# A change to a kernel

A Trainium2 kernel in raw Bass. Each change is traced through the code before it is run; then its result is given, and at the end why.

## The inputs

From the reference program:

~~~python
kernel_name = 'mk_sandwich_d1_jaxref_r4_b998a3'
~~~

The reference program's inputs, by name, type and shape:

~~~text
L0_attn_x: float32 [2, 2048, 256]
L0_attn_in_proj_W: float32 [2048, 256]
L0_attn_in_proj_b: float32 [2048]
L0_attn_conv_w: float32 [512, 4]
L0_attn_conv_b: float32 [512]
L0_attn_dyn_W: float32 [96, 512]
L0_attn_dyn_b: float32 [96]
L0_attn_dt_c: float32 [32]
L0_attn_selB_W: float32 [64, 512]
L0_attn_selC_W: float32 [64, 512]
L0_attn_seldt_W: float32 [32, 512]
L0_attn_beta_W: float32 [32, 512]
L0_attn_beta_b: float32 [32]
L0_attn_rg_W: float32 [32, 512]
L0_attn_rg_b: float32 [32]
L0_attn_ug_W: float32 [32, 512]
L0_attn_ug_b: float32 [32]
L0_attn_Q_W: float32 [1024, 512]
L0_attn_out_W: float32 [256, 512]
L0_attn_D: float32 [512]
L0_attn_rms_w: float32 [256]
L0_attn_gn_w: float32 [512]
L0_attn_gn_b: float32 [512]
L0_ffn_Wr: float32 [256, 8]
L0_ffn_W1: float32 [8, 256, 1024]
L0_ffn_b1: float32 [8, 1024]
L0_ffn_W2: float32 [8, 1024, 256]
L0_ffn_b2: float32 [8, 256]
~~~

## The kernel

This version passes the check below. Parts that the changes do not touch are left out, as marked.

~~~python
from contextlib import ExitStack
import concourse.bass as bass
from concourse import mybir
F32 = mybir.dt.float32
U32 = mybir.dt.uint32
ALU = mybir.AluOpType
ACT = mybir.ActivationFunctionType
AX = mybir.AxisListType
P = 128
B, S, DM, DI, H, HD = 2, 2048, 256, 512, 32, 16
L = S // P
KM, KI = DM // P, DI // P
NCH = S // 512
NSM = 11
E, FF = 8, 1024
FT = FF // P
# ... lines 17 to 20 left out
def build(nc, x, wv, wz, wk, wq, wsm, wo, cols, bk_row, bsm_row, dtc_row, rope, ident_d, group_d,
          wr, w1, b1, w2, b2, out):
    with ExitStack() as ctx:
        def sb(name, shape, dt=F32):
            return ctx.enter_context(nc.sbuf_tensor(name, shape, dt))
        def sem(name):
            return ctx.enter_context(nc.semaphore(name))
        kap = sb("kap", [P, L * 1024])
        uT = sb("uT", [P, KI * S])
        xnT = sb("xnT", [P, KM, S])
# ... lines 31 to 33 left out
        wo_s = sb("wo_s", [P, KI, DM])
        coef = sb("coef", [P, 11 * 512])
        work = sb("work", [P, 7680])
        col = sb("col", [P, NCOL])
        bk_s = sb("bk_s", [1, 2 * DI])
        bsm_s = sb("bsm_s", [P, NSM * H])
        dtc_s = sb("dtc_s", [P, H])
# ... lines 41 to 43 left out
        endf = sb("endf", [P, 12 * H])
        small = sb("small", [P, 576])
        wr_s = sb("wr_s", [P, KM, E])
        idx = sb("idx", [1, 8], U32)
        ps = ctx.enter_context(nc.psum_tensor("ps", [P, 8, 512], F32))
# ... lines 49 to 62 stand in the diff
        w1_s = uT[:, 0:4096].rearrange("p (e k n) -> p e k n", e=2, k=KM)
        w2_s = uT[:, 4096:8192].rearrange("p (e f n) -> p e f n", e=2, f=FT)
        cf = coef[:].rearrange("p (q j h) -> p q j h", q=11, j=L)
        G_, H_, RHO, CV, CVS = 0, 4, 8, 9, 10
        r_tok = kap4[:, :, 1, 0:DM]
        x1_tok = kap4[:, :, 0, 0:DM]
        PSt = work[:, 0:3072].rearrange("p (a c n) -> p a c n", a=2, c=3)
        tmp = work[:, 3072:7680]
        mt = work[:, 0:3072].rearrange("p (c o g i) -> p c o g i", o=2, g=KI, i=3)
        st6 = small[:, 0:96].rearrange("p (j s) -> p j s", s=6)
        mv = small[:, 96:128].rearrange("p (j s) -> p j s", s=2)
        mean1, rs1 = small[:, 128:144], small[:, 144:160]
        t0, t1, t2 = small[:, 160:176], small[:, 176:192], small[:, 192:208]
        gst6 = small[:, 208:304].rearrange("p (g n s) -> p g n s", g=KI, n=NCH)
        gmv = small[:, 304:312].rearrange("p (g s) -> p g s", s=2)
        gq = small[:, 312:320].rearrange("p (g s) -> p g s", s=2)
        gA, gB, gt = small[:, 320:324], small[:, 324:328], small[:, 328:332]
# ... lines 80 to 82 left out
        lg, mx8, wrow, wbc = small[0:1, 376:384], small[0:1, 384:392], small[0:1, 392:396], small[:, 396:398]
        eps5, eps6 = small[:, 398:399], small[:, 399:400]
# ... lines 85 to 87 left out
        rs2, m2 = small[:, 480:496], small[:, 496:512]
        one_c = small[:, 512:513]
        x_loaded = sem("x_loaded")
        xr_loaded = sem("xr_loaded")
# ... lines 92 to 98 stand in the diff
        v_ready = sem("v_ready")
        v_done = sem("v_done")
        conv_done = sem("conv_done")
        u_ready = sem("u_ready")
        sm_ready = sem("sm_ready")
# ... lines 104 to 109 stand in the diff
        kq_ready = sem("kq_ready")
        kq_used = sem("kq_used")
# ... lines 112 to 116 left out
        scan_done = sem("scan_done")
# ... lines 118 to 128 left out
        o_used = sem("o_used")
        x2_ready = sem("x2_ready")
        x2t_ready = sem("x2t_ready")
# ... lines 132 to 138 stand in the diff
        h_ready = sem("h_ready")
        h_done = sem("h_done")
        f_ready = sem("f_ready")
        f_used = sem("f_used")
        out_ready = sem("out_ready")
        consts_loaded = sem("consts_loaded")
        const_ready = sem("const_ready")
        vec_chain = sem("vec_chain")
        act_chain = sem("act_chain")
        def ybuf(j):
            return tmp[:, 4096:4608] if j % 2 else work[:, 2560:3072]
        def szb(i):
            return work[:, (i % 2) * 512:(i % 2 + 1) * 512]
        def y2(n):
            return work[:, 2048 + (n % 2) * 2048:2048 + (n % 2 + 1) * 2048].rearrange("p (g t) -> p g t", g=KI)
        def hbuf(i):
            return work[:, (i % 4) * 512:(i % 4 + 1) * 512]
        def HS(n):
            return work[:, n * 512:(n + 1) * 512].rearrange("p (j h) -> p j h", j=L)
        block = ctx.enter_context(nc.Block())
        @block.sync
        def _(sp):
            def load(dst, src):
# ... lines 162 to 169 stand in the diff
                sp.dma_start(wv_s, wv.rearrange("(k p) n -> p k n", p=P)).then_inc(wa_loaded, 16)
                sp.dma_start(wsm_s, wsm.rearrange("(k p) n -> p k n", p=P)).then_inc(wa_loaded, 16)
            load_x(0)
            load(ident[:], ident_d[:])
            load(col[:], cols[:])
            load_wa(0)
            load(wk_s[:], wk.rearrange("(k p) i n -> p k i n", p=P))
            load(bk_s[:], bk_row[:])
            load(bsm_s[:], bsm_row.to_broadcast([P, NSM * H]))
            load(dtc_s[:], dtc_row.to_broadcast([P, H]))
            load(wz_s[:], wz.rearrange("(k p) n -> p k n", p=P))
            load(wo_s[:], wo.rearrange("(k p) n -> p k n", p=P))
            load(wr_s[:], wr.rearrange("(k p) n -> p k n", p=P))
# ... lines 183 to 198 stand in the diff
                                 ).then_inc(ex_loaded, 16)
                    sp.dma_start(w2_s[:, e], w2[bass.ds(ex, 1)].rearrange("e (f p) n -> p (e f) n", p=P)
                                 ).then_inc(ex_loaded, 16)
                    sp.dma_start(b1_s[:, e], b1[bass.ds(ex, 1)].rearrange("e p f -> p (e f)")
# ... lines 203 to 211 stand in the diff
            def normed_x(b):
                for j in range(L):
                    pe.wait_ge(xc_ready, b * L + j + 1)
                    if j >= 2:
                        pe.wait_ge(xt_done, b * L + j - 1)
                    for k in range(KM):
                        t = tr(ps[:, 4 + j % 2, k * P:(k + 1) * P], x_c[:, j, k * P:(k + 1) * P], ident[:])
                    t.then_inc(xt_ready, 1)
            def values(b):
                pe.wait_ge(wa_loaded, b * 32 + 32)
                pe.wait_ge(xt_done, b * L + L)
                for i in range(KI * NCH):
                    g, n = i // NCH, i % NCH
                    if i >= 4:
                        pe.wait_ge(v_done, b * NV + i - 3)
                    for k in range(KM):
                        t = mm(ps[:, i % 4, :], wv_s[:, k, g * P:(g + 1) * P], xnT[:, k, n * 512:(n + 1) * 512],
# ... lines 229 to 239 left out
            def token_u(b, i, j):
                if i >= 2:
                    pe.wait_ge(ut_used, 2 * L * b + i - 1)
                for g in range(KI):
                    t = tr(ps[:, 4 + i % 2, g * P:(g + 1) * P], uT3[:, g, j * P:(j + 1) * P], ident[:])
                t.then_inc(ut_ready, 1)
            def keys(b):
                pe.wait_ge(v_done, b * NV + KI * NCH)
# ... lines 248 to 258 left out
            def turn_ends(b):
                pe.wait_ge(kq_used, 2 * L * b + L)
                pe.wait_ge(ut_used, 2 * L * b + L)
                for o in range(2):
                    pe.wait_ge(end_ready, b * 2 + o + 1)
                    for c in range(3):
                        for g in range(KI):
                            t = tr(ps[:, 3 * o + c, g * P:(g + 1) * P],
                                   tmp[:, 3072 + c * 512 + g * P:3072 + c * 512 + (g + 1) * P], ident[:])
                    t.then_inc(end_turned, 1)
            def turn_starts(b):
                pe.wait_ge(scan_done, b + 1)
                hist = tmp[:, 0:129 * 12].rearrange("p (c g i) -> p i g c", g=KI, i=3)
                for o in range(2):
                    for g in range(KI):
                        t = tr(ps[:, 6 + o, g * P:(g + 1) * P], hist[:, o, g, 0:P], ident[:])
                t.then_inc(start_ready, 1)
            def turn_y(b, j):
                pe.wait_ge(y_ready, b * L + j + 1)
                if j >= 2:
                    pe.wait_ge(yt_done, b * L + j - 1)
                else:
                    pe.wait_ge(start_used, b + 1)
                for g in range(KI):
                    t = tr(ps[:, 6 + j % 2, g * P:(g + 1) * P], ybuf(j)[:, g * P:(g + 1) * P], ident[:])
                t.then_inc(yt_ready, 1)
            def queries(b):
# ... lines 286 to 291 stand in the diff
                        for k in range(KI):
# ... lines 293 to 303 stand in the diff
                pe.wait_ge(gq_ready, b + 1)
                mm(ps[:, 6, 0:8], group[:], gq.rearrange("p g s -> p (g s)"),
                   start=True, stop=True).then_inc(gsum_ready, 1)
            def gates_and_output(b):
                pe.wait_ge(kq_used, 2 * L * b + 2 * L)
                pe.wait_ge(ut_used, 2 * L * b + 2 * L)
                def z(n):
                    for g in range(KI):
# ... lines 312 to 314 left out
                        for k in range(KM):
                            t = mm(ps[:, i % 4, :], wz_s[:, k, g * P:(g + 1) * P],
# ... lines 317 to 319 left out
                for n in range(NCH):
                    if n + 1 < NCH:
                        z(n + 1)
                    pe.wait_ge(y2_ready, b * NV + (n + 1) * KI)
                    for q in range(4):
                        j = 4 * n + q
                        if j >= 2:
                            pe.wait_ge(o_used, b * L + j - 1)
# ... lines 328 to 331 left out
            def turn_x2(b):
                for j in range(L):
                    pe.wait_ge(x2_ready, b * L + j + 1)
# ... lines 335 to 339 left out
            def router(b):
# ... lines 341 to 346 left out
                mm(ps[:, 7, 0:2], onerow[:], wrow[:, 0:2], start=True, stop=True).then_inc(wb_ready, 1)
            def experts(b):
# ... lines 349 to 358 left out
                def down(n, f):
                    i = n * 2 * FT + f
                    pe.wait_ge(h_done, b * NF + i + 1)
                    for q in range(4):
                        if f == 0 and n > 0:
                            pe.wait_ge(f_used, b * L + 4 * (n - 1) + q + 1)
                        t = mm(ps[:, 4 + q, 0:DM], hbuf(i)[:, q * P:(q + 1) * P], w2_s[:, f // FT, f % FT, :],
                               start=(f == 0), stop=(f == 2 * FT - 1))
                        if f == 2 * FT - 1:
                            t.then_inc(f_ready, 1)
# ... lines 369 to 375 left out
            for b in range(B):
                normed_x(b)
# ... lines 378 to 388 left out
        def _(act):
            n_chain = [0]
            af = nc.scalar.activation
            def link(ins):
                n_chain[0] += 1
# ... lines 394 to 404 stand in the diff
                        t = af(xnT[:, k, j * P:(j + 1) * P], ps[:, 4 + j % 2, k * P:(k + 1) * P], ACT.Copy,
                               scale=col[:, C_RMS + k:C_RMS + k + 1])
# ... lines 407 to 413 stand in the diff
                            act.wait_ge(conv_done, b * KI + g - 1)
                        for n in range(NCH):
                            i = g * NCH + n
                            act.wait_ge(v_ready, b * NV + i + 1)
                            af(vbuf[g % 2][:, 3 + 4 * n:7 + 4 * n, :],
                               ps[:, i % 4, :].rearrange("p (j c) -> p j c", c=P),
                               ACT.Identity, bias=col[:, C_BV + g:C_BV + g + 1]).then_inc(v_done, 1)
                    if g >= 1:
                        act.wait_ge(conv_done, b * KI + g)
                        af(uT3[:, g - 1, :], cacc[(g - 1) % 2], ACT.Silu).then_inc(u_ready, 1)
            def heads(b):
                act.wait_ge(hd_vec, b * 5 + 1)
                for t, src in ((HS(0), sall[:, 0]), (HS(1), sall[:, 3]), (sp_t, dtc_s[:])):
                    link(af(t, src, ACT.Abs))
                    link(af(t, t, ACT.Exp, scale=-1.0))
                    af(t, t, ACT.Ln, bias=one_c).then_inc(hd_act, 1)
                af(sall[:, 8:11], sall[:, 8:11], ACT.Sigmoid).then_inc(hd_act, 1)
                act.wait_ge(hd_vec, b * 5 + 2)
                af(HS(4), HS(3), ACT.Abs).then_inc(hd_act, 1)
                act.wait_ge(hd_vec, b * 5 + 3)
                af(HS(9), HS(9), ACT.Ln).then_inc(hd_act, 1)
                act.wait_ge(hd_vec, b * 5 + 4)
                af(HS(9), HS(9), ACT.Tanh, scale=0.5).then_inc(hd_act, 1)
                act.wait_ge(hd_vec, b * 5 + 5)
                af(work[:, 12 * 512:15 * 512], work[:, 9 * 512:12 * 512], ACT.Sqrt).then_inc(hd_act, 1)
            def passes(b):
                act.wait_ge(end_turned, b * 2 + 2)
                for o in range(2):
                    for i in range(3):
                        t = af(mt[:, :, o, :, i].rearrange("p c g -> p g c"),
                               ps[:, 3 * o + i, :].rearrange("p (g c) -> p g c", g=KI), ACT.Copy)
                    t.then_inc(mt_ready, 1)
                for j in range(L):
# ... lines 447 to 453 stand in the diff
                    if i >= 2:
# ... lines 455 to 480 stand in the diff
                heads(b)
                passes(b)
# ... lines 483 to 485 left out
        def _(dve):
            n_chain = [0]
            v = nc.vector
            def link(ins):
# ... lines 490 to 524 stand in the diff
                    V, acc = vbuf[g % 2], cacc[g % 2].rearrange("p (j c) -> p j c", c=P)
                    if g >= 2:
# ... lines 527 to 530 left out
                    link(tsc(acc, V[:, 3:19, :], w(3), col[:, C_CB + g:C_CB + g + 1], MUL, ADD))
                    for k in (2, 1):
                        link(stt(acc, V[:, k:k + L, :], w(k), acc, MUL, ADD))
# ... lines 534 to 539 stand in the diff
                    dve.wait_ge(sm_done, b * L + j + 1)
                tt(HS(2), sall[:, 1], sall[:, 2], ADD).then_inc(hd_vec, 1)
# ... lines 542 to 546 left out
                link(stt(HS(0), sall[:, 0], 0.0, HS(0), MAX, ADD))
                link(stt(HS(1), sall[:, 3], 0.0, HS(1), MAX, ADD))
                link(stt(spc, dtc_s[:], 0.0, sp_t, MAX, ADD))
                dve.wait_ge(hd_act, b * 8 + 4)
                dve.wait_ge(hd_act, b * 8 + 5)
                link(stt(HS(5), HS(4), 1e-4, HS(0), ADD, ADD))
                link(v.reciprocal(HS(5), HS(5)))
                link(tt(HS(5), HS(5), spc.unsqueeze(1).to_broadcast([P, L, H]), MUL))
                link(tt(HS(5), HS(5), HS(1), ADD))
                link(stt(HS(6), HS(5), 0.5, HS(0), MUL, MUL))
                link(stt(HS(7), HS(5), 0.5, HS(3), MUL, MUL))
# ... lines 558 to 567 left out
                tsc(HS(9), HS(9), 1e-19, None, MAX).then_inc(hd_vec, 1)
# ... lines 569 to 579 left out
                tt(HS(9), HS(9), sall[:, 9], MUL).then_inc(hd_vec, 1)
                dve.wait_ge(hd_vec, b * 5 + 4)
                dve.wait_ge(hd_act, b * 8 + 7)
                link(tsc(HS(4), HS(9), -1.0, 1.0, MUL, ADD))
                link(v.reciprocal(HS(4), HS(4)))
                link(stt(HS(9), HS(9), -2.0, HS(4), MUL, MUL))
                tsc(HS(9), HS(9), 1e-6, None, MAX).then_inc(hd_vec, 1)
                dve.wait_ge(hd_vec, b * 5 + 5)
                dve.wait_ge(hd_act, b * 8 + 8)
                vp, rho, sbeta = HS(12), HS(13), HS(14)
                link(v.reciprocal(HS(5), rho))
                link(tt(HS(10), HS(10), HS(5), MUL))
                link(tt(HS(10), HS(10), rho, ADD))
                link(tsc(rho, HS(10), 0.5, None, MUL))
                link(tt(HS(10), rho, HS(5), MUL))
                link(tsc(HS(10), HS(10), -1.0, 2.0, MUL, ADD))
                link(tt(HS(5), HS(5), HS(10), MUL))
                link(v.tensor_copy(cf[:, RHO], rho))
                link(tt(HS(2), vp, sbeta, MUL))
                link(tt(cf[:, CV], HS(2), sall[:, 10], MUL))
# ... lines 600 to 629 stand in the diff
                link(v.tensor_copy(ef[:, 1, 2], Sn[:, L - 1]))
                link(tsc(ef[:, 2, 2], Sn[:, L - 1], -1.0, None, MUL))
                for c in range(2):
                    link(tt(ef[:, :, c], ef[:, :, 2], HS(5)[:, 0:1].to_broadcast([P, 4, H]), MUL))
            def by_head(ap, n):
# ... lines 635 to 644 stand in the diff
                link(v.memset(PSt[:, 1, 1], 1.0))
                X = tmp[:, 0:2048].rearrange("p (a i n) -> p a i n", a=2, i=2)
                g = tmp[:, 2048:3072].rearrange("p (a n) -> p a n", a=2)
                vs = tmp[:, 3072:3584]
                T = tmp[:, 3584:4608].rearrange("p (a n) -> p a n", a=2)
                def key_product(i, c):
                    K = by_head(ps[:, 2 * (i % 2) + c, :], 0).unsqueeze(1).to_broadcast([P, 2, H, HD])
                    dst = T if c else kap4[:, L - 1 - i]
                    return tt(by_head(dst, 1), K, wide(cf[:, G_ + c:G_ + c + 3:2, L - 1 - i]), MUL)
                def P_times_k(i):
                    return tt(X, PSt[:, :, 0:2], kap4[:, L - 1 - i].unsqueeze(1).to_broadcast([P, 2, 2, DI]), MUL)
# ... lines 656 to 659 left out
                link(tt(kap4[:, L - 1], kap4[:, L - 1], T, ADD))
# ... lines 661 to 663 left out
                for i in range(L):
# ... lines 665 to 669 left out
                    tt(by_head(vs, 0), by_head(ps[:, 4 + i % 2, :], 0), wide(cf[:, CVS, j]), MUL).then_inc(ut_used, 1)
                    dve.wait_ge(vec_chain, n_chain[0])
# ... lines 672 to 676 left out
                    dve.wait_ge(vec_chain, n_chain[0])
                    step(tt(PSt[:, :, 0:2], PSt[:, :, 0:2], X, SUB))
                    if i + 1 < L:
                        dve.wait_ge(kq_used, 2 * L * b + i + 2)
                        step(tt(kap4[:, j - 1], kap4[:, j - 1], T, ADD))
                    if i + 2 < L:
                        dve.wait_ge(kq_ready, 2 * L * b + i + 3)
                        step(key_product(i + 2, 0))
                    else:
                        dve.wait_ge(vec_chain, n_chain[0])
                    step(tt(T, g, vs.unsqueeze(1).to_broadcast([P, 2, DI]), MUL))
                    if i + 1 < L:
                        step(P_times_k(i + 1))
                dve.wait_ge(vec_chain, n_chain[0])
                link(tt(PSt[:, :, 2], PSt[:, :, 2], T, ADD))
            def chunk_scan(b):
                ef = endf[:].rearrange("p (o a c h) -> p o a c h", o=2, a=2, c=3)
                X = tmp[:, 0:3072].rearrange("p (a c n) -> p a c n", a=2, c=3)
                M = tmp[:, 3072:4608].rearrange("p (c n) -> p c n", c=3)
                for o in range(2):
                    for a in range(2):
                        link(tt(by_head(X[:, a], 1), by_head(PSt[:, a], 1), wide(ef[:, o, a]), MUL))
                    if o:
                        dve.wait_ge(end_turned, b * 2 + 1)
# ... lines 701 to 719 stand in the diff
                sr = work[:, 1024:2048].rearrange("p (i n) -> p i n", i=2)
                Y = tmp[:, 0:1024].rearrange("p (i n) -> p i n", i=2)
                e, vh = tmp[:, 1024:1536], tmp[:, 1536:2048]
                T0 = tmp[:, 2048:3072].rearrange("p (i n) -> p i n", i=2)
                T1 = tmp[:, 3072:4096].rearrange("p (i n) -> p i n", i=2)
                def value(j):
                    dve.wait_ge(ut_ready, 2 * L * b + L + j + 1)
                    tt(by_head(vh, 0), by_head(ps[:, 4 + j % 2, :], 0), wide(cf[:, CV, j]), MUL).then_inc(ut_used, 1)
                def turned(j, c):
                    return tt(by_head(T1 if c else T0, 1), by_head(st[:, c], 0).unsqueeze(1).to_broadcast([P, 2, H, HD]),
                              wide(cf[:, H_ + c:H_ + c + 3:2, j]), MUL)
                dve.wait_ge(start_ready, b + 1)
                v.tensor_copy(st, ps[:, 6:8, :]).then_inc(start_used, 1)
                value(0)
                dve.wait_ge(start_used, b + 1)
                for j in range(L + 1):
                    rec, outp = j < L, j >= 1
                    k = kap4[:, min(j, L - 1)]
                    if rec:
                        rho = cf[:, RHO, j].unsqueeze(1).unsqueeze(3).to_broadcast([P, 2, H, HD])
                        step(tt(by_head(sr, 1), by_head(st, 1), rho, MUL))
                        dve.wait_ge(ut_used, 2 * L * b + L + j + 1)
                    else:
                        dve.wait_ge(vec_chain, n_chain[0])
                    if outp:
                        step(turned(j - 1, 0))
                    else:
                        dve.wait_ge(vec_chain, n_chain[0])
# ... lines 748 to 751 left out
                    if not (rec and outp):
                        dve.wait_ge(vec_chain, n_chain[0])
# ... lines 754 to 757 left out
                    if not (rec and outp):
                        dve.wait_ge(vec_chain, n_chain[0])
                    if rec:
                        step(tt(e, vh, e, SUB))
                    if outp:
                        dve.wait_ge(kq_ready, 2 * L * b + L + j)
                        tt(T0, T0, ps[:, 2 * ((j - 1) % 2):2 * ((j - 1) % 2) + 2, :], MUL).then_inc(kq_used, 1)
                    dve.wait_ge(vec_chain, n_chain[0])
                    if rec:
                        step(tt(Y, k, e.unsqueeze(1).to_broadcast([P, 2, DI]), MUL))
# ... lines 768 to 772 left out
                    dve.wait_ge(vec_chain, n_chain[0])
                    if rec:
                        step(tt(st, sr, Y, ADD))
# ... lines 776 to 779 left out
                    dve.wait_ge(vec_chain, n_chain[0])
                    if j % 4 == 2 and j > 4:
                        group_stats(b, j // 4 - 1)
                dve.wait_ge(y_ready, b * L + L)
                group_stats(b, NCH - 1)
# ... lines 785 to 792 stand in the diff
                link(tt(gq[:, :, 1], gmv[:, :, 0], gmv[:, :, 0], MUL))
                tt(gq[:, :, 1], gq[:, :, 1], gmv[:, :, 1], ADD).then_inc(gq_ready, 1)
                dve.wait_ge(gq_ready, b + 1)
                dve.wait_ge(gsum_ready, b + 1)
# ... lines 797 to 815 stand in the diff
                    for g in range(KI):
                        i = n * KI + g
                        ty = work[:, 1024 + (i % 2) * 512:1536 + (i % 2) * 512]
                        link(tsc(ty.rearrange("p (j c) -> p j c", c=P), kap4[:, 4 * n:4 * n + 4, 0, g * P:(g + 1) * P], gA[:, g:g + 1], gB[:, g:g + 1], MUL, ADD))
# ... lines 820 to 823 left out
                        stt(y2(n)[:, g, :], uT3[:, g, n * 512:(n + 1) * 512], col[:, C_D + g:C_D + g + 1], ty, MUL, ADD).then_inc(y2_ready, 1)
                        dve.wait_ge(y2_ready, b * NV + i + 1)
# ... lines 826 to 840 stand in the diff
                tsc(pooled, pooled, 1.0 / S, None, MUL).then_inc(pooled_ready, 1)
                dve.wait_ge(pooled_ready, b + 1)
                dve.wait_ge(logit_ready, b + 1)
# ... lines 844 to 852 stand in the diff
                dve.wait_ge(wrow_ready, b + 1)
                dve.wait_ge(wb_ready, b + 1)
                link(v.tensor_copy(wbc, ps[:, 7, 0:2]))
                dve.wait_ge(ex_loaded, b * 128 + 128)
                b2c = coef[:, 4096:4096 + DM]
                link(tsc(b2c, b2c, wbc[:, 0:1], None, MUL))
                link(stt(b2c, coef[:, 4096 + DM:4096 + 2 * DM], wbc[:, 1:2], b2c, MUL, ADD))
                link(tsc(w2_s[:, 0], w2_s[:, 0], wbc[:, 0:1], None, MUL))
                tsc(w2_s[:, 1], w2_s[:, 1], wbc[:, 1:2], None, MUL).then_inc(w2s_ready, 1)
# ... lines 862 to 887 stand in the diff
                chunk_scan(b)
                pass_2(b)
# ... lines 890 to 895 stand in the diff
        return nc.dram_tensor(f"in_{name}", a.shape, F32, kind="ExternalInput").ap()
    args = {name: dram(name, a) for name, a in arrays.items()}
    out = nc.dram_tensor("out", (B, S, DM), F32, kind="ExternalOutput").ap()
    build(nc, **args, out=out)
def kernel(**inputs):
# ... lines 901 to 904 left out
    W, bias = t["a_in_proj_W"], t["a_in_proj_b"]
# ... lines 906 to 914 left out
    bsm = np.concatenate([dynb, np.zeros(5 * H, np.float32), t["a_beta_b"], t["a_rg_b"], t["a_ug_b"]])
# ... lines 916 to 934 left out
~~~

## The check

Each version is built for the chip and then run in the instruction-level simulator with its race detector on. The run must end, and the outputs must be finite and agree with the reference within bounds. A version can fail by a data race, a semaphore race, a deadlock, NaN or inf, wrong values, a read of memory that it has not written, or a refusal by the build. The simulator fills memory that was never written with NaN and refuses most reads of bytes that still belong to an earlier tile.

## Change 1, to the kernel above

~~~diff
--- before.py
+++ after.py
@@ -49,14 +49,12 @@
         kap4 = kap[:].rearrange("p (j i n) -> p j i n", j=L, i=2)
         VB = 19 * P
         vbuf = [kap[:, i * VB:(i + 1) * VB].rearrange("p (j c) -> p j c", c=P) for i in range(2)]
-        cacc = [kap[:, 2 * VB + i * S:2 * VB + (i + 1) * S] for i in range(2)]
+        cacc = [work[:, i * S:(i + 1) * S] for i in range(2)]
         sall = kap[:, 2 * VB + 2 * S:2 * VB + 2 * S + L * NSM * H].rearrange(
             "p (j q h) -> p q j h", j=L, q=NSM)
         sall_j = kap[:, 2 * VB + 2 * S:2 * VB + 2 * S + L * NSM * H].rearrange("p (j n) -> p j n", j=L)
         uT3 = uT[:].rearrange("p (g t) -> p g t", g=KI)
-        x_in = uT[:, 0:L * DM].rearrange("p (j d) -> p j d", j=L)
-        x_c = uT[:, L * DM:2 * L * DM].rearrange("p (j d) -> p j d", j=L)
-        x_re = coef[:, 0:L * DM].rearrange("p (j d) -> p j d", j=L)
+        x_c = coef[:, 0:L * DM].rearrange("p (j d) -> p j d", j=L)
         wv_s = wshare[:, 0:KM * DI].rearrange("p (k n) -> p k n", k=KM)
         wsm_s = wshare[:, KM * DI:KM * DI + KI * NSM * H].rearrange("p (k n) -> p k n", k=KI)
         wq_s = wshare[:, :].rearrange("p (k i n) -> p k i n", k=KI, i=2)
@@ -92,7 +90,8 @@
         wa_loaded = sem("wa_loaded")
         wq_loaded = sem("wq_loaded")
         ex_loaded = sem("ex_loaded")
-        out_stored = sem("out_stored")
+        out_first = sem("out_first")
+        out_last = sem("out_last")
         xc_ready = sem("xc_ready")
         xt_ready = sem("xt_ready")
         xt_done = sem("xt_done")
@@ -104,6 +103,8 @@
         sm_done = sem("sm_done")
         hd_vec = sem("hd_vec")
         hd_act = sem("hd_act")
+        x_asked = sem("x_asked")
+        x_rooted = sem("x_rooted")
         st_vec = sem("st_vec")
         st_act = sem("st_act")
         rope_loaded = sem("rope_loaded")
@@ -132,7 +133,7 @@
         x2t_done = sem("x2t_done")
         pooled_ready = sem("pooled_ready")
         logit_ready = sem("logit_ready")
-        idx_ready = sem("idx_ready")
+        idx_cady = sem("idx_cady")
         wrow_ready = sem("wrow_ready")
         wb_ready = sem("wb_ready")
         w2s_ready = sem("w2s_ready")
@@ -162,8 +163,8 @@
                 sp.dma_start(dst, src).then_inc(consts_loaded, 16)
             def load_x(b):
                 if b > 0:
-                    sp.wait_ge(f_ready, b * L)
-                sp.dma_start(x_in, x[b].rearrange("(c j) d -> c j d", j=L)).then_inc(x_loaded, 16)
+                    sp.wait_ge(x2_ready, b * L)
+                sp.dma_start(x_c, x[b].rearrange("(c j) d -> c j d", j=L)).then_inc(x_loaded, 16)
             def load_wa(b):
                 if b > 0:
                     sp.wait_ge(kq_ready, b * 2 * L)
@@ -183,16 +184,13 @@
             load(group[:], group_d[:])
             for b in range(B):
                 if b > 0:
-                    load_x(b)
-                    load_wa(b)
-                if b > 0:
                     sp.wait_ge(f_ready, b * L)
                 sp.dma_start(HS(14), rope[:]).then_inc(rope_loaded, 16)
                 sp.wait_ge(sm_ready, b * L + L)
                 sp.dma_start(wq_s, wq.rearrange("(k p) i n -> p k i n", p=P)).then_inc(wq_loaded, 16)
                 sp.wait_ge(y_ready, b * L + L)
-                sp.dma_start(x_re, x[b].rearrange("(c j) d -> c j d", j=L)).then_inc(xr_loaded, 16)
-                sp.wait_ge(idx_ready, b + 1)
+                sp.dma_start(x_c, x[b].rearrange("(c j) d -> c j d", j=L)).then_inc(xr_loaded, 16)
+                sp.wait_ge(idx_cady, b + 1)
                 for e in range(2):
                     ex = sp.value_load(idx[0:1, e:e + 1], min_val=0, max_val=E - 1)
                     sp.dma_start(w1_s[:, e], w1[bass.ds(ex, 1)].rearrange("e (k p) n -> p (e k) n", p=P)
@@ -203,9 +201,15 @@
                                  ).then_inc(ex_loaded, 16)
                     sp.dma_start(coef[:, 4096 + e * DM:4096 + (e + 1) * DM],
                                  b2[bass.ds(ex, 1)].to_broadcast([P, DM])).then_inc(ex_loaded, 16)
-                sp.wait_ge(out_ready, b + 1)
-                sp.dma_start(out[b].rearrange("(c j) d -> c j d", j=L), x1_tok).then_inc(out_stored, 16)
-            sp.wait_ge(out_stored, 16 * B)
+                if b + 1 < B:
+                    load_x(b + 1)
+                    load_wa(b + 1)
+                for n in range(NCH):
+                    sp.wait_ge(out_ready, b * NCH + n + 1)
+                    sp.dma_start(out[b].rearrange("(c j) d -> c j d", j=L)[:, 4 * n:4 * n + 4], x1_tok[:, 4 * n:4 * n + 4]
+                                 ).then_inc(out_first if n < 2 else out_last, 16)
+            sp.wait_ge(out_first, 32 * B)
+            sp.wait_ge(out_last, 32 * B)
         @block.tensor
         def _(pe):
             mm, tr = nc.tensor.matmul, nc.tensor.transpose
@@ -286,6 +290,7 @@
                 pe.wait_ge(wq_loaded, b * 16 + 16)
                 pe.wait_ge(mt_ready, b * 2 + 2)
                 for j in range(L):
+                    token_u(b, L + j, j)
                     if j >= 2:
                         pe.wait_ge(kq_used, 2 * L * b + L + j - 1)
                     for c in range(2):
@@ -293,11 +298,11 @@
                             t = mm(ps[:, 2 * (j % 2) + c, :], uT3[:, k, j * P:(j + 1) * P], wq_s[:, k, c, :],
                                    start=(k == 0), stop=(k == KI - 1))
                     t.then_inc(kq_ready, 1)
-                    token_u(b, L + j, j)
                     if j == 0:
                         turn_starts(b)
-                    if j >= 1:
-                        turn_y(b, j - 1)
+                    if j >= 2:
+                        turn_y(b, j - 2)
+                turn_y(b, L - 2)
                 turn_y(b, L - 1)
             def group_sums(b):
                 pe.wait_ge(yt_done, b * L + L)
@@ -394,11 +399,13 @@
                 ins.then_inc(act_chain, 1)
                 act.wait_ge(act_chain, n_chain[0])
             def root(b, k, dst, src, eps):
-                act.wait_ge(st_vec, b * 6 + k)
+                act.wait_ge(st_vec, b * 7 + k)
                 af(dst, src, ACT.Sqrt, bias=eps).then_inc(st_act, 1)
+            def x_roots(b):
+                for k, (src, eps) in enumerate(((mv[:, :, 1], eps5), (t0, eps6))):
+                    act.wait_ge(x_asked, b * 2 + k + 1)
+                    af(t1, src, ACT.Sqrt, bias=eps).then_inc(x_rooted, 1)
             def normed_x(b):
-                root(b, 1, t1, mv[:, :, 1], eps5)
-                root(b, 2, t1, t0, eps6)
                 for j in range(L):
                     act.wait_ge(xt_ready, b * L + j + 1)
                     for k in range(KM):
@@ -407,7 +414,7 @@
                     t.then_inc(xt_done, 1)
             def values_and_u(b):
                 if b > 0:
-                    act.wait_ge(out_stored, 16 * b)
+                    act.wait_ge(out_first, 32 * b)
                 for g in range(KI + 1):
                     if g < KI:
                         if g >= 2:
@@ -447,7 +454,7 @@
                     act.wait_ge(yt_ready, b * L + j + 1)
                     af(kap4[:, j, 0, :], ps[:, 6 + j % 2, :], ACT.Copy).then_inc(yt_done, 1)
             def gates_and_norms(b):
-                root(b, 3, gt, gt, eps5)
+                root(b, 1, gt, gt, eps5)
                 for i in range(KI * NCH):
                     g = i % KI
                     act.wait_ge(z_ready, b * NV + i + 1)
@@ -455,26 +462,33 @@
                         act.wait_ge(y2_ready, b * NV + i - 1)
                     af(szb(i), ps[:, i % 4, :], ACT.Silu, bias=col[:, C_BZ + g:C_BZ + g + 1]
                        ).then_inc(sz_ready, 1)
-                root(b, 4, t1, mv[:, :, 1], eps5)
-                root(b, 5, t1, mv[:, :, 1], eps5)
+                root(b, 2, t1, mv[:, :, 1], eps5)
+                root(b, 3, t1, mv[:, :, 1], eps5)
                 for j in range(L):
                     act.wait_ge(x2t_ready, b * L + j + 1)
                     for k in range(KM):
                         t = af(xnT[:, k, j * P:(j + 1) * P], ps[:, 6 + j % 2, k * P:(k + 1) * P], ACT.Identity,
                                accum_out=pool_j[:, k, j:j + 1])
                     t.then_inc(x2t_done, 1)
+            def chunk_root(b, n):
+                root(b, 4 + n, t1[:, 4 * n:4 * n + 4], mv[:, 4 * n:4 * n + 4, 1], eps5)
             def experts(b):
-                act.wait_ge(idx_ready, b + 1)
+                act.wait_ge(idx_cady, b + 1)
                 af(wrow[:, 2:3], wrow[:, 3:4], ACT.Exp).then_inc(st_act, 1)
+                if b + 1 < B:
+                    x_roots(b + 1)
                 act.wait_ge(ex_loaded, b * 128 + 128)
                 for i in range(NCH * 2 * FT):
                     f = i % (2 * FT)
                     act.wait_ge(h_ready, b * NF + i + 1)
                     af(hbuf(i), ps[:, i % 4, :], ACT.Gelu, bias=b1_s[:, f // FT, f % FT:f % FT + 1]
                        ).then_inc(h_done, 1)
-                root(b, 6, t1, mv[:, :, 1], eps5)
+                    if i >= 2 * FT and f == 5:
+                        chunk_root(b, i // (2 * FT) - 1)
+                chunk_root(b, NCH - 1)
             act.wait_ge(consts_loaded, 16 * 10)
             act.wait_ge(const_ready, 1)
+            x_roots(0)
             for b in range(B):
                 normed_x(b)
                 values_and_u(b)
@@ -490,35 +504,42 @@
                 n_chain[0] += 1
                 ins.then_inc(vec_chain, 1)
                 dve.wait_ge(vec_chain, n_chain[0])
+            def step(ins):
+                n_chain[0] += 1
+                ins.then_inc(vec_chain, 1)
+                dve.wait_ge(vec_chain, n_chain[0] - 1)
             tt, tsc = v.tensor_tensor, v.tensor_scalar
             def stt(o, a, s1, c, op0, op1):
                 return v.scalar_tensor_tensor(out=o, in0=a, scalar=s1, in1=c, op0=op0, op1=op1)
             MUL, ADD, SUB, MAX = ALU.mult, ALU.add, ALU.subtract, ALU.max
-            def stats(j, src):
-                link(v.bn_stats(st6[:, j, :], src))
-                link(v.bn_aggr(mv[:, j, :], st6[:, j, :]))
+            def stats(js, src):
+                for j in js:
+                    step(v.bn_stats(st6[:, j, :], src[:, j, :]))
+                dve.wait_ge(vec_chain, n_chain[0])
+                for j in js:
+                    step(v.bn_aggr(mv[:, j, :], st6[:, j, :]))
+                dve.wait_ge(vec_chain, n_chain[0])
             def inverse_std(b, k):
                 v.tensor_copy(m2, mv[:, :, 0]).then_inc(st_vec, 1)
-                dve.wait_ge(st_vec, b * 6 + (k if k < 6 else 6))
-                dve.wait_ge(st_act, b * 7 + k)
+                dve.wait_ge(st_vec, b * 7 + k)
+                dve.wait_ge(st_act, b * 8 + k)
                 link(v.reciprocal(rs2, t1))
             def normed_x(b):
                 dve.wait_ge(x_loaded, b * 16 + 16)
-                for j in range(L):
-                    stats(j, x_in[:, j, :])
-                v.tensor_copy(mean1, mv[:, :, 0]).then_inc(st_vec, 1)
-                dve.wait_ge(st_vec, b * 6 + 1)
-                dve.wait_ge(st_act, b * 7 + 1)
+                stats(range(L), x_c)
+                v.tensor_copy(mean1, mv[:, :, 0]).then_inc(x_asked, 1)
+                dve.wait_ge(x_asked, b * 2 + 1)
+                dve.wait_ge(x_rooted, b * 2 + 1)
                 link(v.reciprocal(rs1, t1))
                 link(tt(t0, rs1, rs1, MUL))
-                tt(t0, t0, mv[:, :, 1], MUL).then_inc(st_vec, 1)
-                dve.wait_ge(st_vec, b * 6 + 2)
-                dve.wait_ge(st_act, b * 7 + 2)
+                tt(t0, t0, mv[:, :, 1], MUL).then_inc(x_asked, 1)
+                dve.wait_ge(x_asked, b * 2 + 2)
+                dve.wait_ge(x_rooted, b * 2 + 2)
                 link(v.reciprocal(t2, t1))
                 link(tt(t2, t2, rs1, MUL))
                 for j in range(L):
-                    tsc(x_c[:, j, :], x_in[:, j, :], mean1[:, j:j + 1], t2[:, j:j + 1], SUB, MUL).then_inc(xc_ready, 1)
-                    dve.wait_ge(xc_ready, b * L + j + 1)
+                    tsc(x_c[:, j, :], x_c[:, j, :], mean1[:, j:j + 1], t2[:, j:j + 1], SUB, MUL).then_inc(xc_ready, 1)
+                dve.wait_ge(xc_ready, b * L + L)
             def convolution(b):
                 for g in range(KI):
                     dve.wait_ge(v_done, b * NV + (g + 1) * NCH)
@@ -534,6 +555,8 @@
                     stt(acc, V[:, 0:L, :], w(0), acc, MUL, ADD).then_inc(conv_done, 1)
                     dve.wait_ge(conv_done, b * KI + g + 1)
             def heads(b):
+                if b > 0:
+                    dve.wait_ge(out_last, 32 * b)
                 for j in range(L):
                     dve.wait_ge(sm_ready, b * L + j + 1)
                     tt(sall_j[:, j, :], ps[:, 6 + j % 2, 0:NSM * H], bsm_s[:], ADD).then_inc(sm_done, 1)
@@ -600,30 +623,31 @@
                 link(tt(HS(0), HS(0), HS(5), MUL))
                 link(tt(HS(1), HS(1), HS(5), MUL))
                 link(v.tensor_copy(work[:, 3072:3584 + 512].rearrange("p (q j h) -> p q j h", q=2, j=L)[:, :, 0], work[:, 0:1024].rearrange("p (q j h) -> p q j h", q=2, j=L)[:, :, 0]))
+                turn = work[:, 3072:4096].rearrange("p (q j h) -> p q j h", q=2, j=L)
+                prod = work[:, 1024:1088].rearrange("p (q h) -> p q h", q=2)
+                link(v.memset(HS(8)[:, L - 1], 1.0))
                 for j in range(1, L):
-                    o = work[:, 3072:4096].rearrange("p (q j h) -> p q j h", q=2, j=L)
-                    prod = work[:, 1024:1088].rearrange("p (q h) -> p q h", q=2)
-                    link(tt(prod, o[:, :, j - 1], HS(0)[:, j:j + 1].to_broadcast([P, 2, H]), MUL))
-                    link(tt(HS(3)[:, 0], o[:, 1, j - 1], HS(1)[:, j], MUL))
-                    link(tt(HS(3)[:, 1], o[:, 0, j - 1], HS(1)[:, j], MUL))
-                    link(tt(o[:, 0, j], prod[:, 0], HS(3)[:, 0], SUB))
-                    link(tt(o[:, 1, j], prod[:, 1], HS(3)[:, 1], ADD))
+                    step(tt(prod, turn[:, :, j - 1], HS(0)[:, j:j + 1].to_broadcast([P, 2, H]), MUL))
+                    step(tt(HS(3)[:, 0], turn[:, 1, j - 1], HS(1)[:, j], MUL))
+                    step(tt(HS(3)[:, 1], turn[:, 0, j - 1], HS(1)[:, j], MUL))
+                    step(tt(turn[:, 0, j], prod[:, 0], HS(3)[:, 0], SUB))
+                    step(tt(turn[:, 1, j], prod[:, 1], HS(3)[:, 1], ADD))
+                    step(tt(HS(8)[:, L - 1 - j], HS(8)[:, L - j], rho[:, L - j], MUL))
+                dve.wait_ge(vec_chain, n_chain[0])
                 C, Sn = HS(6), HS(7)
-                link(v.memset(HS(8)[:, L - 1], 1.0))
-                for j in range(L - 1, 0, -1):
-                    link(tt(HS(8)[:, j - 1], HS(8)[:, j], rho[:, j], MUL))
                 link(tt(cf[:, CVS], cf[:, CV], HS(8), MUL))
-                link(tt(HS(5)[:, 0], HS(8)[:, 0], rho[:, 0], MUL))
-                link(tt(HS(2), sbeta, sall[:, 4], MUL))
-                link(tt(HS(3), sbeta, sall[:, 5], MUL))
-                link(tt(cf[:, G_ + 0], C, HS(2), MUL))
-                link(stt(cf[:, G_ + 1], Sn, -1.0, HS(3), MUL, MUL))
-                link(tt(cf[:, G_ + 2], Sn, HS(2), MUL))
-                link(tt(cf[:, G_ + 3], C, HS(3), MUL))
-                link(tt(cf[:, H_ + 0], C, sall[:, 6], MUL))
-                link(tt(cf[:, H_ + 1], Sn, sall[:, 6], MUL))
-                link(stt(cf[:, H_ + 2], Sn, -1.0, sall[:, 7], MUL, MUL))
-                link(tt(cf[:, H_ + 3], C, sall[:, 7], MUL))
+                step(tt(HS(5)[:, 0], HS(8)[:, 0], rho[:, 0], MUL))
+                step(tt(HS(2), sbeta, sall[:, 4], MUL))
+                step(tt(HS(3), sbeta, sall[:, 5], MUL))
+                step(tt(cf[:, G_ + 0], C, HS(2), MUL))
+                step(stt(cf[:, G_ + 1], Sn, -1.0, HS(3), MUL, MUL))
+                step(tt(cf[:, G_ + 2], Sn, HS(2), MUL))
+                step(tt(cf[:, G_ + 3], C, HS(3), MUL))
+                step(tt(cf[:, H_ + 0], C, sall[:, 6], MUL))
+                step(tt(cf[:, H_ + 1], Sn, sall[:, 6], MUL))
+                step(stt(cf[:, H_ + 2], Sn, -1.0, sall[:, 7], MUL, MUL))
+                step(tt(cf[:, H_ + 3], C, sall[:, 7], MUL))
+                dve.wait_ge(vec_chain, n_chain[0])
                 ef = endf[:].rearrange("p (q c h) -> p q c h", q=4, c=3)
                 link(v.tensor_copy(ef[:, 0, 2], C[:, L - 1]))
                 link(v.tensor_copy(ef[:, 3, 2], C[:, L - 1]))
@@ -635,10 +659,6 @@
                 return ap.rearrange("p i (h d) -> p i h d", h=H) if n else ap.rearrange("p (h d) -> p h d", h=H)
             def wide(ap):
                 return ap.unsqueeze(len(ap.shape)).to_broadcast([*ap.shape, HD])
-            def step(ins):
-                n_chain[0] += 1
-                ins.then_inc(vec_chain, 1)
-                dve.wait_ge(vec_chain, n_chain[0] - 1)
             def pass_1(b):
                 link(v.memset(work[:, 0:3072], 0.0))
                 link(v.memset(PSt[:, 0, 0], 1.0))
@@ -701,19 +721,41 @@
                     tt(M, X[:, 0], X[:, 1], ADD).then_inc(end_ready, 1)
                     dve.wait_ge(end_ready, b * 2 + o + 1)
                 hist = tmp[:, 0:129 * 12].rearrange("p (c g i) -> p c g i", g=KI, i=3)
+                flat = tmp[:, 0:129 * 12].rearrange("p (c n) -> p c n", n=12)
                 prod = tmp[:, 1600:1624].rearrange("p (q o g i) -> p q o g i", q=2, o=2, g=2)
+                maps2 = tmp[:, 1664:3200].rearrange("p (c o g i) -> p c o g i", o=2, g=KI, i=3)
+                maps4 = tmp[:, 3200:3968].rearrange("p (c o g i) -> p c o g i", o=2, g=KI, i=3)
                 link(v.memset(hist, 1.0))
                 link(v.memset(hist[:, 0, :, 0:2], 0.0))
                 dve.wait_ge(mt_ready, b * 2 + 2)
-                for c in range(P - 1):
+                for src, dst, n in ((mt, maps2, P // 2), (maps2, maps4, P // 4)):
+                    X = [coef[:, a * 1024:a * 1024 + n * 12].rearrange("p (c g i) -> p c g i", g=KI, i=3)
+                         for a in range(2)]
+                    for o in range(2):
+                        for a in range(2):
+                            step(tt(X[a], src[:, 1::2, o, :, a:a + 1].to_broadcast([P, n, KI, 3]), src[:, 0::2, a], MUL))
+                        dve.wait_ge(vec_chain, n_chain[0])
+                        link(tt(dst[:, :, o], X[0], X[1], ADD))
+                        link(tt(dst[:, :, o, :, 2], dst[:, :, o, :, 2], src[:, 1::2, o, :, 2], ADD))
+                for c in range(P // 4 - 1):
                     for q in range(2):
-                        step(tt(prod[:, q], mt[:, c, :, 2 * q:2 * q + 2],
-                                hist[:, c, 2 * q:2 * q + 2].unsqueeze(1).to_broadcast([P, 2, 2, 3]), MUL))
+                        step(tt(prod[:, q], maps4[:, c, :, 2 * q:2 * q + 2],
+                                hist[:, 4 * c, 2 * q:2 * q + 2].unsqueeze(1).to_broadcast([P, 2, 2, 3]), MUL))
                     for q in range(2):
-                        step(v.tensor_reduce(hist[:, c + 1, 2 * q:2 * q + 2, 0:2].rearrange("p g o -> p o g"),
+                        step(v.tensor_reduce(hist[:, 4 * c + 4, 2 * q:2 * q + 2, 0:2].rearrange("p g o -> p o g"),
                                              prod[:, q], AX.X, ADD))
                 dve.wait_ge(vec_chain, n_chain[0])
-                v.tensor_copy(hist[:, 0, :, 2], hist[:, 1, :, 2]).then_inc(scan_done, 1)
+                for src, d, n in ((maps2, 2, P // 4), (mt, 1, P // 2)):
+                    X = coef[:, 0:n * 24].rearrange("p (c o n) -> p c o n", c=n, o=2)
+                    for o in range(2):
+                        step(tt(X[:, :, o], src[:, 0::2, o].rearrange("p c g i -> p c (g i)"),
+                                flat[:, 0:P:2 * d], MUL))
+                    dve.wait_ge(vec_chain, n_chain[0])
+                    for o in range(2):
+                        step(v.tensor_reduce(hist[:, d:P:2 * d, :, o], X[:, :, o].rearrange("p c (g i) -> p c g i", i=3),
+                                             AX.X, ADD))
+                    dve.wait_ge(vec_chain, n_chain[0])
+                v.tensor_copy(hist[:, P, :, 2], hist[:, 0, :, 2]).then_inc(scan_done, 1)
                 dve.wait_ge(scan_done, b + 1)
             def pass_2(b):
                 st = work[:, 0:1024].rearrange("p (i n) -> p i n", i=2)
@@ -785,8 +827,9 @@
             def group_stats(b, n):
                 dve.wait_ge(yt_done, b * L + 4 * n + 4)
                 for g in range(KI):
-                    link(v.bn_stats(gst6[:, g, n, :], kap4[:, 4 * n:4 * n + 4, 0, g * P:(g + 1) * P]))
+                    step(v.bn_stats(gst6[:, g, n, :], kap4[:, 4 * n:4 * n + 4, 0, g * P:(g + 1) * P]))
             def group_norm(b):
+                dve.wait_ge(vec_chain, n_chain[0])
                 for g in range(KI):
                     link(v.bn_aggr(gmv[:, g, :], gst6[:, g].rearrange("p n s -> p (n s)")))
                 link(v.tensor_copy(gq[:, :, 0], gmv[:, :, 0]))
@@ -797,19 +840,22 @@
                 link(v.tensor_copy(gsb, ps[:, 6, 0:8].rearrange("p (g s) -> p g s", s=2)))
                 link(tt(gt, gsb[:, :, 0], gsb[:, :, 0], MUL))
                 tt(gt, gsb[:, :, 1], gt, SUB).then_inc(st_vec, 1)
-                dve.wait_ge(st_vec, b * 6 + 3)
-                dve.wait_ge(st_act, b * 7 + 3)
+                dve.wait_ge(st_vec, b * 7 + 1)
+                dve.wait_ge(st_act, b * 8 + 1)
                 link(v.reciprocal(gA, gt))
                 link(tt(gA, gA, col[:, C_GW:C_GW + KI], MUL))
                 link(tt(gB, gsb[:, :, 0], gA, MUL))
                 link(tt(gB, col[:, C_GB:C_GB + KI], gB, SUB))
             def residual(b, n):
-                for j in range(4 * n, 4 * n + 4):
-                    link(tsc(r_tok[:, j], x_re[:, j], mean1[:, j:j + 1], rs1[:, j:j + 1], SUB, MUL))
+                js = range(4 * n, 4 * n + 4)
+                for j in js:
+                    step(tsc(r_tok[:, j], x_c[:, j], mean1[:, j:j + 1], rs1[:, j:j + 1], SUB, MUL))
+                dve.wait_ge(vec_chain, n_chain[0])
+                for j in js:
                     dve.wait_ge(o_ready, b * L + j + 1)
                     tt(r_tok[:, j], r_tok[:, j], ps[:, 4 + j % 2, 0:DM], ADD).then_inc(o_used, 1)
-                    dve.wait_ge(o_used, b * L + j + 1)
-                    stats(j, r_tok[:, j])
+                dve.wait_ge(o_used, b * L + 4 * n + 4)
+                stats(js, r_tok)
             def gates_and_norms(b):
                 dve.wait_ge(xr_loaded, b * 16 + 16)
                 for n in range(NCH):
@@ -826,15 +872,16 @@
                     if n >= 1:
                         residual(b, n - 1)
                 residual(b, NCH - 1)
-                inverse_std(b, 4)
-                for j in range(L):
-                    link(tsc(r_tok[:, j], r_tok[:, j], m2[:, j:j + 1], rs2[:, j:j + 1], SUB, MUL))
-                    link(tt(x1_tok[:, j], r_tok[:, j], x_re[:, j], ADD))
-                    stats(j, x1_tok[:, j])
-                inverse_std(b, 5)
+                inverse_std(b, 2)
+                for j in range(L):
+                    step(tsc(r_tok[:, j], r_tok[:, j], m2[:, j:j + 1], rs2[:, j:j + 1], SUB, MUL))
+                dve.wait_ge(vec_chain, n_chain[0])
+                link(tt(x1_tok, r_tok, x_c, ADD))
+                stats(range(L), x1_tok)
+                inverse_std(b, 3)
                 for j in range(L):
                     tsc(r_tok[:, j], x1_tok[:, j], m2[:, j:j + 1], rs2[:, j:j + 1], SUB, MUL).then_inc(x2_ready, 1)
-                    dve.wait_ge(x2_ready, b * L + j + 1)
+                dve.wait_ge(x2_ready, b * L + L)
             def router(b):
                 dve.wait_ge(x2t_done, b * L + L)
                 link(v.tensor_reduce(pooled, pool_j, AX.X, ADD))
@@ -844,9 +891,9 @@
                 link(v.tensor_copy(lg, ps[0:1, 6, 0:E]))
                 link(v.max(mx8, lg))
                 link(v.max_index(idx[:], mx8, lg))
-                tt(wrow[:, 3:4], mx8[:, 1:2], mx8[:, 0:1], SUB).then_inc(idx_ready, 1)
-                dve.wait_ge(idx_ready, b + 1)
-                dve.wait_ge(st_act, b * 7 + 6)
+                tt(wrow[:, 3:4], mx8[:, 1:2], mx8[:, 0:1], SUB).then_inc(idx_cady, 1)
+                dve.wait_ge(idx_cady, b + 1)
+                dve.wait_ge(st_act, b * 8 + 4)
                 link(tsc(wrow[:, 1:2], wrow[:, 2:3], 1.0, None, ADD))
                 link(v.reciprocal(wrow[:, 0:1], wrow[:, 1:2]))
                 tt(wrow[:, 1:2], wrow[:, 0:1], wrow[:, 2:3], MUL).then_inc(wrow_ready, 1)
@@ -862,26 +909,31 @@
                 dve.wait_ge(w2s_ready, b + 1)
             def experts(b):
                 b2c = coef[:, 4096:4096 + DM]
-                for j in range(L):
-                    dve.wait_ge(f_ready, b * L + j + 1)
-                    tt(r_tok[:, j], ps[:, 4 + j % 4, 0:DM], b2c, ADD).then_inc(f_used, 1)
-                    dve.wait_ge(f_used, b * L + j + 1)
-                    stats(j, r_tok[:, j])
-                inverse_std(b, 7)
-                for j in range(L):
-                    link(tsc(r_tok[:, j], r_tok[:, j], m2[:, j:j + 1], rs2[:, j:j + 1], SUB, MUL))
-                    if j < L - 1:
-                        link(tt(x1_tok[:, j], r_tok[:, j], x1_tok[:, j], ADD))
-                tt(x1_tok[:, L - 1], r_tok[:, L - 1], x1_tok[:, L - 1], ADD).then_inc(out_ready, 1)
-                dve.wait_ge(out_ready, b + 1)
+                for n in range(NCH):
+                    js = range(4 * n, 4 * n + 4)
+                    for j in js:
+                        dve.wait_ge(f_ready, b * L + j + 1)
+                        tt(r_tok[:, j], ps[:, 4 + j % 4, 0:DM], b2c, ADD).then_inc(f_used, 1)
+                    dve.wait_ge(f_used, b * L + 4 * n + 4)
+                    stats(js, r_tok)
+                    cs = slice(4 * n, 4 * n + 4)
+                    v.tensor_copy(m2[:, cs], mv[:, cs, 0]).then_inc(st_vec, 1)
+                    dve.wait_ge(st_vec, b * 7 + 4 + n)
+                    dve.wait_ge(st_act, b * 8 + 5 + n)
+                    link(v.reciprocal(rs2[:, cs], t1[:, cs]))
+                    for j in js:
+                        step(tsc(r_tok[:, j], r_tok[:, j], m2[:, j:j + 1], rs2[:, j:j + 1], SUB, MUL))
+                    dve.wait_ge(vec_chain, n_chain[0])
+                    tt(x1_tok[:, cs], r_tok[:, cs], x1_tok[:, cs], ADD).then_inc(out_ready, 1)
+                dve.wait_ge(out_ready, b * NCH + NCH)
             link(v.memset(eps5, 1e-5))
             link(v.memset(eps6, 1e-6))
             link(v.memset(one_c, 1.0))
             v.memset(onerow[:], 1.0).then_inc(const_ready, 1)
             dve.wait_ge(const_ready, 1)
             dve.wait_ge(consts_loaded, 16 * 10)
+            normed_x(0)
             for b in range(B):
-                normed_x(b)
                 convolution(b)
                 heads(b)
                 pass_1(b)
@@ -890,6 +942,8 @@
                 group_norm(b)
                 gates_and_norms(b)
                 router(b)
+                if b + 1 < B:
+                    normed_x(b + 1)
                 experts(b)
 def program(nc, arrays):
     def dram(name, a):
~~~

### Trace

1. Hunks in order.
- `cacc` moves from `kap` to `work[:, 0:4096]`. `x_in`, `x_c` and `x_re` become one `x_c = coef[:, 0:4096]`.
- `out_stored` splits into `out_first` and `out_last`; `x_asked` and `x_rooted` are new; `idx_ready` is renamed `idx_cady`.
- SP: `load_x` waits on `x2_ready`; the next batch's loads are issued before the output stores, which become four chunks.
- PE: in `queries`, `token_u` moves up and `turn_y` lags by two.
- ACT: `x_roots`, `chunk_root`, root counts of 7 and 8.
- DVE: `step` moves up; `stats` takes groups; `normed_x` works in place; `heads` interleaves two recurrences; `chunk_scan` becomes a tree; `residual` and `experts` are grouped; `normed_x(b + 1)` runs before `experts(b)`.

2. Is `x_c` in `coef` free when loaded? `load_x(1)` waits `x2_ready >= 16`. The last batch 0 read is `tt(x1_tok, r_tok, x_c, ADD)`, linked before any `x2_ready`. The expert bias rows sit at `coef[:, 4096:4608]`, outside 0:4096. `heads(1)` overwrites `x_c` with `cf` only after `v_done`, which follows `values` waiting `xt_done` for all 16, so PE's reads are over. Closed.

3. Does `cacc` in `work` meet other users? In batch 1 the first `acc` write follows DVE's wait for the 16th `f_ready` of batch 0 (count 16), so PE has read every `hbuf`. In `heads`, the first `work` write is `HS(2)` = 1024:1536, after `sm_ready` for all 16 tokens. The small projections contract all of `uT`, hence follow the Silu reads; their waits are in left-out lines 229-239. Rope at 7168:7680 is clear.

4. Output stores. `x1_tok` chunk n occupies `kap` columns 4096n on. `vbuf` spans 0:4864, chunks 0 and 1; ACT waits `out_first >= 32*b`, two stores of 16. `sall` starts at 4864 + 4096 = 8960 and ends at 14592, chunks 2 and 3; DVE waits `out_last >= 32*b`. Both waits ask for the full total, so no partial count passes them.

5. Semaphore counts per batch. `st_vec`: `group_norm` 1, `inverse_std` 2 and 3, chunks 4 to 7: total 7. `st_act`: roots 1 to 3, Exp 4, chunks 5 to 8: total 8. `root(b, 4 + n)` matches `b * 7 + 4 + n`, and DVE waits `b * 8 + 5 + n`. `x_asked` and `x_rooted` reach 2 per batch. They agree.

6. `step` leaves one earlier instruction unfinished at the next issue. In `heads`, j=1: `prod`, `HS(3)[0]`, `HS(3)[1]`, `turn[0]`, `turn[1]`, `HS(8)[14]`. `turn[0]` reads `HS(3)[0]` from two back; `turn[1]` reads `HS(3)[1]` from two back; the next `prod` reads `turn[1]` from two back, with `HS(8)` between. At j=15 it writes `HS(8)[0]` from `HS(8)[1]` and `rho[1]`, as the old loop ended. In the coefficient run, `G_+0` reads `HS(2)` two back and `G_+1` reads `HS(3)` two back. Closed.

7. `chunk_scan`. `maps2` is 64·24 = 1536 columns (1664:3200), `maps4` 768 (3200:3968); `hist` ends at 1548 and `prod` is 1600:1624. `maps4` overlaps `M`, which PE reads; `mt_ready` follows ACT's wait on `end_turned`. `X` in `coef[:, 0:2048]` covers only `G_` rows, dead after `pass_1`. Composition multiplies odd maps by even maps and adds the odd offset in column 2, the right order. The chain c=0..30 writes `hist[4..124]`; fills give 2, 6..126 and then 1, 3..127. The 128 starts PE reads are all written.

8. `queries`: can PE stall? At j=2 `token_u` needs `ut_used` 17 within the batch, from `value(0)`, which follows `turn_starts` issued at j=0. At middle j=8, `turn_y(6)` needs y 7, made in DVE trip 7 from query 6; value 8's transpose was already issued. At the end `turn_y(14)` and `turn_y(15)` follow. The exact place of later `value` calls is left out in 776-779, but token j is now issued before any wait on trip j-1. No cycle shows.

9. ACT in `experts` blocks at i=21 on chunk 0's request. That needs `f_ready` for n=0, hence `h_done` 16, already given. DVE passes `normed_x(1)` through `x_roots(1)`, which ACT runs before the expert loop. No cycle.

10. What did the old position of DVE `normed_x(1)` order? PE's batch 1 starts with `pe.wait_ge(xc_ready, b * L + j + 1)` and then `tr(ps[:, 4 + j % 2, ...])`. Formerly the 17th `xc_ready` came after all of DVE `experts(0)`, so also after the last reads `tt(r_tok[:, j], ps[:, 4 + j % 4, 0:DM], b2c, ADD)`. Now `normed_x(b + 1)` raises `xc_ready` to 32 before `experts(b)` begins.

11. Following the last trip: PE issues `down(3, 15)`, writing banks 4 to 7, with `f_ready` 61 to 64 over four matmuls counted within its loop (in batch terms 13 to 16, since the count is one per token). The figures are corrected here: `L` is 16, so `f_ready` ends at 16. `down` waits `f_used` only for the preceding chunk, at most 12. PE then enters `normed_x(1)`: `xc_ready >= 17` is already met, and j=0 and j=1 have no `xt_done` wait. It transposes into bank 4 columns 0:256 and bank 5 columns 0:256.

12. DVE reads those same columns for j=12 (4 + 12 % 4 = 4) and j=13 (bank 5), after `f_ready` 13 and 14. Does anything hold PE for `f_used` 13 and 14? The printed `normed_x` has none. From j=2, `xt_done` needs ACT past `chunk_root(0, 3)`, which follows DVE's reads, so only j=0 and 1 are exposed. Lines 369-375 and 378-388 are left out; an `f_used` wait there would close this, but the earlier order had no need of one. The Trainium skill's PSUM page says a TensorE write against a VectorE access in one bank and quadrant is not arbitrated and needs a semaphore.

13. Weighing: storage, counts, steps and the tree all close. The one open place is PE's first two batch 1 transposes into banks 4 and 5 against DVE's reads of the last expert chunk, unordered on every schedule by the printed lines. The forecast is a data race; overwritten values would only be its consequence.

Verdict before the run: it fails with a data race (chance of passing: 20 in 100).

### Result

The version failed with a data race.

~~~text
PsumBankConflict: PSUM bank conflict (core 0): DVE READ(ps) and the earlier PE WRITE(ps) both use PSUM bank 4, partitions 0-31, and nothing orders them: the earlier instruction is PE instruction #1094 and engine DVE is only synchronized with PE instructions through #1089.
Prior Instruction I-1661 :  PE Matmult out=[dt.float32@ps_set+2176:[[4096, 128], [1, 128]]] in=[dt.float32@ident_set:[[128, 128], [1, 128]], dt.float32@coef_set+128:[[5632, 128], [1, 128]]] start_tensor_calc=True stop_tensor_calc=True is_transpose=True tile_size=(128, 128) tile_position=(0, 0)  update:S[xt_ready]++1
Current Instruction I-6375 : DVE TensorTensor wait:S[f_ready]>=13 out=[dt.float32@kap_set+12800:[[16384, 128], [1, 256]]] in=[dt.float32@ps_set+2048:[[4096, 128], [1, 256]], dt.float32@coef_set+4096:[[5632, 128], [1, 256]]] op=AluOpType.add  update:S[f_used]++1
~~~

## Trying a fix

Steps 10 to 12 found it. I-1661 is the batch 1 transpose for j=0, k=1: `coef_set+128` into bank 4. I-6375 is the batch 0 add for j=12: `kap_set+12800` is 12·1024 + 512. PE needs a wait on batch 0's `f_used`.

~~~diff
--- before.py
+++ after.py
@@ -215,4 +215,6 @@
             mm, tr = nc.tensor.matmul, nc.tensor.transpose
             def normed_x(b):
+                if b > 0:
+                    pe.wait_ge(f_used, b * L)
                 for j in range(L):
                     pe.wait_ge(xc_ready, b * L + j + 1)
~~~

Each batch raises `f_used` 16 times, so waiting for `b * L` puts all batch 0 expert reads of banks 4 to 7 before PE's batch 1 transposes. DVE's last reads need only expert matmuls that PE has already issued, and ACT's roots need no batch 1 work, so no cycle forms. The remaining risk is a second fault, hidden so far, in batch 1 or near left-out lines; the printed counts and storage spans argue against one. Chance of passing: 86 in 100.

The patched version passed the check.

The run confirms that the wait clears the conflict without a deadlock in the check; the patched version was not run on a chip. It cures the fault. It gives up the overlap of transposes 0 and 1 with the last reads, where counts 13 and 14 would have served. "ACT's roots need no batch 1 work" is false: `x_roots(b + 1)` stands before the chunk roots and waits on DVE's `normed_x(1)`, which runs before `experts(0)`. No cycle forms all the same, because DVE's `normed_x(1)` waits for no batch 1 work of PE.

## Why change 1 failed

The deciding rule is the Trainium skill's PSUM page: TensorE and VectorE on one bank and quadrant are not arbitrated, so a semaphore has to order them. Before the change the 17th `xc_ready` followed all of DVE's `experts(0)`, and for transposes 0 and 1 that alone kept PE off banks 4 and 5. A chip could be harmed too, depending on timing: a collision error, or token 12's sum overwritten.

The trace in hindsight. The forecast was right. Steps 10 to 12 decided it: the lost order through `xc_ready`, then bank 4 against token 12. The message settles step 12's doubt about left-out lines: no `f_used` wait that would close this stood there. Bank 5 with token 13 follows from the same lines; the message does not name it.

Step 11 is false where it says "`f_ready` 61 to 64 over four matmuls"; for n=3 the four increments bring it to 13 through 16, as that step then corrects. Step 8 rested partly on left-out lines 776-779, and step 3 on 229-239; the patched version shares both places and passed, which closes them for the check. The trace named no second fault, and the run showed none.

To carry over. When a block of one engine's work is moved earlier, list every buffer and PSUM bank that its semaphore used to protect by position alone, and check that each write by the consumer it releases is still ordered, directly or through other waits, after the last access of the buffer or bank that it writes.
